# A change to a kernel

A Trainium2 kernel in Tile. Each change is traced through the code before it is run; then its result is given, and at the end why.

## The inputs

The reference program's inputs, by name, type and shape:

~~~text
x: float32 [4, 384, 32, 32]
L0_conv_x_proj_weight: float32 [4, 44, 384]
L0_conv_dt_projs_weight: float32 [4, 384, 12]
L0_conv_dt_projs_bias: float32 [4, 384]
L0_conv_A_logs: float32 [1536, 16]
L0_conv_Ds: float32 [1536]
L0_conv_ln_weight: float32 [384]
L0_conv_ln_bias: float32 [384]
L0_ffn_gate_w: float32 [384, 4]
L0_ffn_gate_b: float32 [4]
L0_ffn_w1: float32 [4, 384, 1536]
L0_ffn_b1: float32 [4, 1536]
L0_ffn_w2: float32 [4, 1536, 384]
L0_ffn_b2: float32 [4, 384]
L1_conv_w_qkv: float32 [512, 384]
L1_conv_w_out: float32 [384, 512]
L1_conv_b_out: float32 [384]
L1_ffn_c_fc_1: float32 [1536, 32]
L1_ffn_c_fc_2: float32 [1, 12]
L1_ffn_c_proj_1: float32 [32, 1536]
L1_ffn_c_proj_2: float32 [12, 1]
~~~

## The kernel

This version passes the check below. Parts that the changes do not touch are left out, as marked.

~~~python
from contextlib import ExitStack, nullcontext
import numpy as np
import concourse.bass as bass
import concourse.tile as tile
from concourse import mybir
from concourse.masks import make_identity
F32 = mybir.dt.float32
I32 = mybir.dt.int32
AF = mybir.ActivationFunctionType
ALU = mybir.AluOpType
AX = mybir.AxisListType
PSUM = bass.MemoryType.PSUM
DRAM = bass.MemoryType.DRAM
P = 128
B = 4
D = 384
DC = D // P
HW = 32
L = HW * HW
HF = 512
NH = L // HF
KG = 4
ORDER = (0, 1, 3, 2)
NS = 16
R = 12
XD = R + 2 * NS
NE = 4
TOP = 2
HID = 1536
FC = HID // P
SLOT = 256
NROW = (TOP * L // P + NE - 1) * P
NFULL = TOP * L // SLOT
NHALF = (NROW - NFULL * SLOT) // P
NSLOT = NFULL + NHALF
HEADS = 8
HD = 64
LIMIT = 1e30
INNER = HEADS * HD
MB = L // P
DB = 32
NB = D // DB
NJ = P // DB
NG = NS // NJ
KR = 32
KJ = D // KR
_COLS = [
# ... lines 48 to 51 left out
    ("lnb", DC),
    ("pj2", KJ),
    ("c2", KJ),
]
COL = {}
_at = 0
for _name, _n in _COLS:
# ... lines 59 to 67 stand in the diff
class Room:
    def __init__(self, tc, ctx, name, bufs):
        self.tc, self.name, self.bufs = tc, name, bufs
        self.sb = ctx.enter_context(tc.tile_pool(name=name, bufs=1, reuse_waits="tile"))
    def open_banks(self, ctx, banks):
        self.banks = banks
        self.ps = ctx.enter_context(
            self.tc.tile_pool(name=self.name + "_ps", bufs=1, space=PSUM, reuse_waits="tile")
        )
    def tile(self, shape, tag, name):
        return self.sb.tile(shape, F32, tag=tag, name=name, bufs=self.bufs.get(tag, 1))
    def bank(self, tag, name):
        return self.ps.tile([P, HF], F32, tag=tag, name=name, bufs=self.banks[tag])
    def two(self, name):
        return self.ps.tile([P, 2, HF], F32, tag="s", name=name, bufs=self.banks["s"])
def halves(i):
    return slice(i * HF, (i + 1) * HF)
class Body:
    def __init__(self, ctx, tc, a):
        self.tc, self.nc, self.a = tc, tc.nc, a
        nc = self.nc
        const = ctx.enter_context(tc.tile_pool(name="const", bufs=1))
        self.const = const
        nc.scalar.preload_act_table_set("natural_log_exp_and_others")
        self.cols = const.tile([P, NCOL], F32, tag="cols", name="cols")
        nc.scalar.dma_start(out=self.cols, in_=a["cols"])
        self.ident = const.tile([P, P], F32, tag="ident", name="ident")
        make_identity(nc, self.ident)
        self.ones = const.tile([P, P], F32, tag="ones", name="ones")
        nc.gpsimd.memset(self.ones, 1.0)
        self.eps5 = const.tile([P, 1], F32, tag="eps5", name="eps5")
        nc.gpsimd.memset(self.eps5, 1e-5)
# ... lines 100 to 104 left out
        lo, hi = COL["c2"]
        nc.vector.tensor_reduce(self.c2sum, self.cols[:, lo:hi], AX.X, ALU.add)
    def exp_again(self, ins):
        with self.tc.issue_after(ins), self.tc.high_priority():
            self.nc.scalar.preload_act_table_set("natural_log_exp_and_others")
# ... lines 110 to 112 left out
    def col(self, name, i):
        at = COL[name][0] + i
        return self.cols[:, at : at + 1]
    def layernorm(self, src, dst, eps, psum, work, parts=range(NH)):
        nc = self.nc
        for i in parts:
            sl = halves(i)
            mean = psum.tile([P, HF], F32, tag="ps", name="ln_mean")
# ... lines 121 to 132 left out
            var = psum.tile([P, HF], F32, tag="ps", name="ln_var")
# ... lines 134 to 141 left out
            rows = psum.tile([P, HF], F32, tag="ps", name="ln_rows")
# ... lines 143 to 149 left out
    def scan_layer(self, x1, between):
        nc, tc, a = self.nc, self.tc, self.a
        with ExitStack() as ctx:
            wp = ctx.enter_context(tc.tile_pool(name="s_w", bufs=1))
            work = ctx.enter_context(tc.tile_pool(name="s_work", bufs=1))
            dram = ctx.enter_context(tc.tile_pool(name="s_dram", bufs=3, space=DRAM))
            dap = ctx.enter_context(tc.tile_pool(name="s_da", bufs=2, space=PSUM))
            psum = ctx.enter_context(tc.tile_pool(name="s_ps", bufs=2, space=PSUM))
# ... lines 158 to 160 left out
            lo, hi = COL["alog"]
# ... lines 162 to 164 left out
            lo, hi = COL["ds"]
# ... lines 166 to 183 left out
            def finish(b, y, i):
                self.layernorm(y, y, self.eps5, psum, work, parts=[i])
                for c in range(DC):
                    ins = nc.scalar.activation(
# ... lines 188 to 190 left out
                    rows = slice(c * P, (c + 1) * P)
# ... lines 192 to 225 left out
                    acc = psum.tile([P, HF], F32, tag="ps", name="acc")
# ... lines 227 to 248 left out
    def project(self, unit, u, wx, work, dram, psum, made):
# ... lines 250 to 253 left out
        def part(c):
# ... lines 255 to 259 left out
        def k2(name, shape=(P, HF)):
# ... lines 261 to 263 left out
        ps = psum.tile([P, HF], F32, tag="ps", name="xd_ps")
# ... lines 265 to 270 left out
        rows = dram.tile([2 * NS, HF], F32, tag="rows", name="rows")
# ... lines 272 to 285 left out
            ps = psum.tile([P, HF], F32, tag="ps", name="dt_ps")
# ... lines 287 to 309 left out
        for c in range(DC):
# ... lines 311 to 318 left out
            rows = slice(c * P, (c + 1) * P)
# ... lines 320 to 325 left out
            ins = nc.sync.dma_start(out=dd[1, rows, :], in_=du).ins
        made.append(ins)
    def chunk(self, unit, first, c, fed, carry, nega, sel, acc, work, dap):
        nc = self.nc
        b, k, i = unit
        bcs, dd, _ = fed
        dtr = []
        for q in range(NJ // 2):
            pair = []
            at = c * P + q * 2 * DB
# ... lines 336 to 347 left out
        for g in range(NG):
            bc = bcs[g]
            out = []
            for q in range(NJ // 2):
# ... lines 352 to 356 left out
                at = ((c * 2 + q) * NG + g) * 2
                for j in range(2):
# ... lines 359 to 370 left out
                    if q == 1:
                        if first:
                            nc.vector.tensor_copy(hold, h[:, last : last + 1])
                        dve = nc.vector.tensor_mul(bx[:, j, :], h, cg).ins
                if q == 0:
                    if first:
                        for j in range(2):
                            nc.vector.tensor_copy(
                                carry[:, at + j : at + j + 1], bx[:, j, last : last + 1]
                            )
                    pool = nc.gpsimd.tensor_mul(
                        bx, bx, cg.unsqueeze(1).to_broadcast([P, 2, HF])
                    ).ins
                out.append(bx)
            for q in range(NJ // 2):
                for j in range(2):
                    lo = (2 * q + j) * DB
                    nc.tensor.matmul(
                        acc[lo : lo + DB, :], sel, out[q][:, j, :],
# ... lines 390 to 392 left out
            yield
    def open_tail(self, ctx):
        nc, tc, a = self.nc, self.tc, self.a
        self.dram = ctx.enter_context(tc.tile_pool(name="t_dram", bufs=1, space=DRAM))
        self.x2 = [
            self.dram.tile([L, D], F32, tag=f"x2_{b}", name=f"x2_{b}") for b in range(B)
        ]
        self.sums = self.const.tile(
            [P, B, HEADS // 2, MB * 2, NH], F32, tag="sums", name="sums"
        )
        return Room(tc, ctx, "t", NARROW)
# ... lines 404 to 422 stand in the diff
        top = room.tile([P, 1], "top", "top")
        nc.vector.tensor_reduce(
            top, self.sums.rearrange("p b t m i -> p (b t m i)"), AX.X, ALU.max
        )
        ps = room.bank("p", "top_ps")
        nc.tensor.matmul(ps[:1, :P], top, self.ident, start=True, stop=True)
        nc.vector.tensor_reduce(top[:1, :], ps[:1, :P], AX.X, ALU.max)
        nc.vector.tensor_scalar(flag, top[:1, :], LIMIT, None, op0=ALU.is_gt)
        return flag
    def tokens(self, b):
# ... lines 433 to 442 stand in the diff
        return mv[:, :, 0], rstd
    def less_mean(self, mean, rstd, room, tag):
        less = room.tile([P, MB], tag, "less")
        ps = room.bank("p", "less_ps")[:, :MB]
        self.nc.scalar.copy(ps, rstd)
        self.nc.vector.scalar_tensor_tensor(less, mean, -1.0, ps, op0=ALU.mult, op1=ALU.mult)
        return less
    def moe_consts(self, room):
# ... lines 451 to 453 left out
        ps = room.bank("p", "wg_ps")
# ... lines 455 to 464 left out
        def count(name, shape, pattern, base=0, channel=0):
            i = wp.tile([P, *shape], I32, tag=name, name=name + "_i")
# ... lines 467 to 470 left out
        before = count("before", [P], [[1, P]], channel=-1)
        nc.vector.tensor_scalar(before, before, 0.0, None, op0=ALU.is_gt)
        self.before = before
# ... lines 474 to 476 left out
        self.full = count("full", [L // P], [[P, L // P]])
        self.slot_at = count("slot_at", [NSLOT], [[1, NSLOT]])
        size = NROW
        self.zero = wp.tile([P, P], F32, tag="zero", name="zero")
        nc.gpsimd.memset(self.zero, 0.0)
        self.rows, self.made = [], []
        for b in range(B):
            self.rows.append(self.dram.tile([size, D], F32, tag=f"rows{b}", name=f"rows{b}"))
            self.made.append(self.dram.tile([size, D], F32, tag=f"made{b}", name=f"made{b}"))
    def clear(self, b):
        nc = self.nc
        self.zeroed = []
        for at in range(0, NROW, P):
            ins = nc.sync.dma_start(
                out=self.rows[b][at : at + P, :].rearrange("p (c d) -> p c d", c=DC),
                in_=self.zero.unsqueeze(1).to_broadcast([P, DC, P]),
            ).ins
            self.depend(ins, self.under_way[b])
            self.zeroed.append(ins)
    def depend(self, later, earlier):
        self.tc.add_manual_dep(
            later, earlier.name,
            mybir.DependencyInfo(mybir.DependencyClass.Sync, mybir.DependencyReason.DATA),
            reason="order",
# ... lines 501 to 508 stand in the diff
        st = room.tile([P, MB, 6], "r_st", "st")
        mv = room.tile([P, MB, 2], "r_mv", "mv")
        rstd = room.tile([P, MB], "r_rstd", "rstd")
        sc = room.tile([P, MB, NE], "sc", "sc")
        for m in [*range(MB // 2, MB, 2), *range(0, MB // 2, 2)]:
            x = room.tile([P, DC, 2 * P], "k4", "x")
            nc.sync.dma_start(out=x, in_=src[:, :, m * P : (m + 2) * P])
            xt = room.tile([P, 2, D], "k4", "xt")
            both = room.two("tt_ps") if b == 0 else None
            for o in range(2):
                ps = room.bank("p", "tt_ps") if both is None else both[:, o, :]
                cols = slice(o * P, (o + 1) * P)
                for c in range(DC):
                    nc.tensor.transpose(ps[:, c * P : (c + 1) * P], x[:, c, cols], self.ident)
                for c in range(DC):
                    nc.tensor.matmul(
                        ps[:, D : D + NE], x[:, c, cols], self.wg[:, c, :],
                        start=(c == 0), stop=(c == DC - 1),
                    )
                if both is None:
                    nc.scalar.copy(xt[:, o, :], ps[:, :D])
                    nc.vector.tensor_copy(sc[:, m + o, :], ps[:, D : D + NE])
            if both is not None:
                nc.scalar.copy(xt, both[:, :, :D])
                nc.vector.tensor_copy(sc[:, m : m + 2, :], both[:, :, D : D + NE])
            for o in range(2):
# ... lines 535 to 545 stand in the diff
                xt = room.tile([P, 2, D], "k4", "xt")
                nc.sync.dma_start(out=xt, in_=self.tokens(b)[:, m : m + 2, :])
            nc.scalar.activation(
                xt[:, m % 2, :], xt[:, m % 2, :], AF.Identity,
                bias=less[:, m : m + 1], scale=rstd[:, m : m + 1],
            )
            for k in range(TOP):
                put = nc.gpsimd.indirect_dma_start(
                    out=self.rows[b][:, :],
                    out_offset=bass.IndirectOffsetOnAxis(ap=pos[:, k, m : m + 1], axis=0),
                    in_=xt[:, m % 2, :], in_offset=None,
                ).ins
                for other in placed:
                    self.tc.declare_no_dep(put, other, reason="rows of different tokens")
# ... lines 560 to 570 stand in the diff
            used_up[0] = lo + int(np.prod(shape[1:]))
            letters = "abcd"[: len(shape) - 1]
            return area[:, lo : used_up[0]].rearrange(
                f"p ({' '.join(letters)}) -> p {' '.join(letters)}",
                **dict(zip(letters, shape[1:])),
            )
        def over(v):
            return v.unsqueeze(2).to_broadcast([P, nt, NE])
        red, prob = small([P, nt]), small([P, nt, NE])
# ... lines 580 to 586 left out
        shape = [P, nt, NE, NE]
        mine = sc.unsqueeze(3).to_broadcast(shape)
        other = prob.unsqueeze(2).to_broadcast(shape)
        above = room.tile(shape, "g_above", "g_above")
        same = small(shape)
        nc.vector.tensor_tensor(above, other, mine, op=ALU.is_gt)
        nc.vector.tensor_tensor(same, other, mine, op=ALU.is_equal)
        nc.vector.tensor_mul(same, same, self.lower.unsqueeze(1).to_broadcast(shape))
        nc.vector.tensor_add(above, above, same)
        rank = room.tile([P, nt, NE], "g_rank", "g_rank")
        number = small([P, nt, NE])
        nc.vector.tensor_reduce(number, above, AX.X, ALU.add)
        chosen = small([P, TOP, nt, NE])
        for k in range(TOP):
            nc.vector.tensor_scalar(chosen[:, k], number, float(k), None, op0=ALU.is_equal)
        nc.vector.tensor_scalar(rank, number, float(TOP), None, op0=ALU.is_lt)
        nc.vector.tensor_mul(prob, prob, rank)
        nc.vector.tensor_reduce(red, prob, AX.X, ALU.add)
        nc.vector.tensor_scalar_add(red, red, 1e-9)
# ... lines 606 to 613 stand in the diff
        cnt = small([P, 2, nt, NE])
        nc.vector.tensor_copy(cnt.rearrange("p t m e -> p (t m e)"), ps[:, : 2 * n])
        run = room.tile([P, nt, NE], "g_run", "g_run")
        nc.vector.memset(run[:, 0, :], 0.0)
        for m in range(nt - 1):
            nc.vector.tensor_add(run[:, m + 1, :], run[:, m, :], cnt[:, 1, m, :])
        total = small([P, NE])
        nc.vector.tensor_add(total, run[:, nt - 1, :], cnt[:, 1, nt - 1, :])
        ns = nt * P // P
        need = room.tile([P, NE, ns], "g_need", "g_need")
        nc.vector.tensor_tensor(
            need, total.unsqueeze(2).to_broadcast([P, NE, ns]),
            self.full[:, :ns].unsqueeze(1).to_broadcast([P, NE, ns]), op=ALU.is_gt,
        )
        used = small([P, 2, NE])
# ... lines 629 to 639 left out
        more = room.tile([P, 1], "g_more", "g_more")
        nc.vector.tensor_scalar(more, pairs[:, NE:], float(NFULL), None, op0=ALU.is_gt)
        at = cnt[:, 0]
        nc.vector.tensor_add(at, at, run[:, :nt, :])
        full, back = room.tile([P, NE], "g_full", "g_full"), small([P, NE])
# ... lines 645 to 659 left out
        ends = room.tile([P, nt, NE], "g_ends", "g_ends")
# ... lines 661 to 668 left out
        row = room.tile([P, nt, NE], "g_row", "g_row")
        nc.vector.tensor_add(row, at, ends)
        pick = room.tile([P, 2, TOP, nt, NE], "g_pick", "g_pick")
        both = [P, TOP, nt, NE]
        nc.vector.tensor_mul(pick[:, 0], chosen, row.unsqueeze(1).to_broadcast(both))
        nc.vector.tensor_mul(pick[:, 1], chosen, sc.unsqueeze(1).to_broadcast(both))
        picked = small([P, 2, TOP, nt])
# ... lines 676 to 679 left out
        pos = room.sb.tile([P, TOP, nt], I32, tag="g_pos", name="g_pos", bufs=2)
        nc.vector.tensor_copy(pos, picked[:, 0])
        def later(n, before, name):
            flags = room.tile([P, n, NE - 1], "g_" + name, "g_" + name)
            nc.vector.tensor_tensor(
                flags, self.slot_at[:, :n].unsqueeze(2).to_broadcast([P, n, NE - 1]),
                before[:, 1:NE].unsqueeze(1).to_broadcast([P, n, NE - 1]), op=ALU.is_ge,
# ... lines 687 to 694 left out
        nc.vector.tensor_sub(
            half[:, 1, :2], ef[:, NFULL : NFULL + 1].to_broadcast([P, 2]), half[:, 0, :2]
        )
        nc.vector.tensor_sub(half[:, 1, 2:], half[:, 0, : NHALF - 2], half[:, 0, 2:])
        nc.vector.scalar_tensor_tensor(
            ef[:, NFULL:], half[:, 1], more, half[:, 0], op0=ALU.mult, op1=ALU.add
        )
        expert = room.sb.tile([P, NSLOT], I32, tag="g_expert", name="g_expert", bufs=2)
        nc.vector.tensor_copy(expert, ef)
# ... lines 704 to 710 stand in the diff
        nw = 4
        wf = FC // nw
        def fetch(s):
            e = nc.values_load(
                expert[0:1, s : s + 1], engines=[mybir.EngineType.SP], min_val=0, max_val=NE - 1
            )
            one = bass.ds(e, 1)
            bb = room.tile([P, FC + D], "bb", "bb")
            nc.sync.dma_start(out=bb, in_=a["bb"][one].rearrange("e p x -> (e p) x"))
            w1, w2 = [], []
            for q in range(nw):
                w = room.tile([P, DC, wf * P], "kw", "w1")
# ... lines 723 to 727 left out
                w1.append(w)
            for q in range(nw):
                w = room.tile([P, wf, D], "kw", "w2")
# ... lines 731 to 735 left out
                w2.append(w)
            return w1, w2, bb
# ... lines 738 to 740 left out
        def gather(s):
            at, size = extent(s)
            xs = room.tile([P, size // P, D], "k4", "xs")
            got = nc.sync.dma_start(
                out=xs, in_=rows[at : at + size, :].rearrange("(t p) d -> p t d", p=P)
            ).ins
            for put in placed:
                self.depend(got, put)
            xc = room.tile([P, DC, size], "k4", "xc")
            ps = room.two("xc_ps").rearrange("p o (r l) -> p (o r) l", l=size)
            for c in range(DC):
                for t in range(size // P):
                    nc.tensor.transpose(
                        ps[:, c, t * P : (t + 1) * P], xs[:, t, c * P : (c + 1) * P], self.ident
                    )
# ... lines 756 to 765 stand in the diff
                    ps = room.two("h_ps").rearrange("p o (r l) -> p (o r) l", l=size)
                else:
                    ps = room.bank("p", "h_ps").rearrange("p (r l) -> p r l", l=size)
                two = not two
                n = ps.shape[1]
                for r in range(n):
                    for c in range(DC):
                        nc.tensor.matmul(
                            ps[:, r, :], w1[(f + r) // wf][:, c, (f + r) % wf * P : ((f + r) % wf + 1) * P],
                            xc[:, c, :], start=(c == 0), stop=(c == DC - 1),
                        )
                for r in range(n):
                    nc.scalar.activation(
# ... lines 779 to 785 stand in the diff
            for t in range(size // P):
                out = room.bank("o", "y_ps")
                for f in range(FC):
                    nc.tensor.matmul(
                        out[:, :D], hs[:, f, t * P : (t + 1) * P], w2[f // wf][:, f % wf, :],
# ... lines 791 to 803 stand in the diff
            d = room.tile([P, MB, P], "k4", "diag")
            nc.gpsimd.tensor_mul(
                d, self.ident.unsqueeze(1).to_broadcast([P, MB, P]),
                gate[:, k, :].unsqueeze(2).to_broadcast([P, MB, P]),
            )
            diag.append(d)
        got = []
        for m in range(MB):
            got.append(room.tile([P, TOP, D], "kw", "got"))
            for k in range(TOP):
                nc.gpsimd.indirect_dma_start(
                    out=got[m][:, k, :], out_offset=None, in_=self.made[b][:, :],
                    in_offset=bass.IndirectOffsetOnAxis(ap=pos[:, k, m : m + 1], axis=0),
                )
        for m in range(0, MB, 2):
            ps = room.two("w_ps")
            for o in range(2):
                for k in range(TOP):
                    nc.tensor.matmul(
                        ps[:, o, :D], diag[k][:, m + o, :], got[m + o][:, k, :],
                        start=(k == 0), stop=(k == TOP - 1),
                    )
            nc.vector.tensor_add(xt[:, m : m + 2, :], xt[:, m : m + 2, :], ps[:, :, :D])
        nc.sync.dma_start(out=self.tokens(b), in_=xt)
        return xt, [got[m][:, 0, :] for m in range(MB)]
    def prologue(self, xt, xn, room):
        nc = self.nc
        mean, rstd = self.stats(xt, self.eps6, room)
        less = self.less_mean(mean, rstd, room, "less")
        for m in range(MB):
# ... lines 834 to 840 stand in the diff
                nc.tensor.transpose(
                    ps[:, m // 4, m % 4 * P : (m % 4 + 1) * P], xn[m][:, c * P : (c + 1) * P],
                    self.ident,
# ... lines 844 to 850 stand in the diff
            nc.sync.dma_start(
                out=wq, in_=a["wqkv"][:, t * P : (t + 1) * P].rearrange("(c p) e -> p c e", p=P)
            )
            w = room.tile([P, L], "kw", "w")
            for i in range(NH):
                ps = room.bank("p", "w_ps")
                for c in range(DC):
                    nc.tensor.matmul(
                        ps, wq[:, c, :], xc[:, c, halves(i)], start=(c == 0), stop=(c == DC - 1)
                    )
                nc.scalar.copy(w[:, halves(i)], ps)
            vt = room.tile([P, MB, P], "kw", "vt")
            for i in range(NH):
                ps = room.bank("p", "v_ps")
                for j in range(HF // P):
                    m = i * (HF // P) + j
                    nc.tensor.transpose(
                        ps[:, j * P : (j + 1) * P], w[:, m * P : (m + 1) * P], self.ident
                    )
                nc.scalar.copy(
                    vt[:, i * (HF // P) : (i + 1) * (HF // P), :].rearrange("p m e -> p (m e)"), ps
                )
            return w, vt
        def scores(t, w, i, j):
            ex = room.tile([P, 2, HF], "k4", "ex")
            ps = room.two("s_ps")
            for o in range(2):
                rows = slice(o * HD, (o + 1) * HD)
                nc.tensor.matmul(
                    ps[:, o, :], w[rows, j * P : (j + 1) * P], w[rows, halves(i)],
                    start=True, stop=True,
                )
            for o in range(2):
                ins = nc.scalar.activation(
                    ex[:, o, :], ps[:, o, :], AF.Exp, scale=HD**-0.5,
                    accum_out=sums[:, t, 2 * j + o, i : i + 1],
                ).ins
            return ex, ins
        def divide(t, att):
            inv = room.tile([P, 2 * MB], "inv", "inv")
            nc.vector.tensor_reduce(inv, sums[:, t], AX.X, ALU.add)
            nc.vector.reciprocal(inv, inv)
            ps = room.bank("p", "inv_ps")
            nc.tensor.matmul(ps[: 2 * MB, :P], inv, self.ident, start=True, stop=True)
            rows = room.tile([2 * MB, P], "inv_rows", "inv_rows")
            nc.vector.tensor_copy(rows, ps[: 2 * MB, :P])
            for i in range(NH):
                ps = room.bank("p", "bc_ps")
                for j in range(HF // P):
                    m = i * (HF // P) + j
                    for o in range(2):
                        at = 2 * m + o
                        nc.tensor.matmul(
                            ps[o * HD : (o + 1) * HD, j * P : (j + 1) * P],
                            self.ident[: 2 * MB, at : at + 1].to_broadcast([2 * MB, HD]),
                            rows, start=True, stop=True,
                        )
                nc.vector.tensor_mul(att[:, halves(i)], att[:, halves(i)], ps)
        steps = [(t, i, j) for t in range(HEADS // 2) for i in range(NH) for j in range(MB)]
# ... lines 910 to 916 stand in the diff
                if t + 1 < HEADS // 2:
                    made.append(project(t + 1))
            if n + 1 < len(steps):
                t2, i2, j2 = steps[n + 1]
                ahead = scores(t2, made[t2][0], i2, j2)
            if j == 0:
                out = room.bank("o", "o_acc")
            for o in range(2):
                cols = slice(o * HD, (o + 1) * HD)
                ins = nc.tensor.matmul(
                    out[cols, :], made[t][1][:, j, cols], ex[:, o, :],
                    start=(j == 0), stop=(j == MB - 1),
                ).ins
                if o == 0:
                    self.depend(ins, last)
            if j == MB - 1:
# ... lines 933 to 950 stand in the diff
        lo, hi = COL["pj2"]
        nc.vector.tensor_mul(
# ... lines 953 to 1018 stand in the diff
            for c in range(DC):
                ps = room.bank("p", "fo_ps")
                for j in range(HF // P):
                    cols = slice(j * P, (j + 1) * P)
                    nc.tensor.matmul(
                        ps[:, cols], pj2[:, c * P : (c + 1) * P], y[:, cols],
# ... lines 1025 to 1031 stand in the diff
                nc.scalar.copy(o, ps)
                nc.sync.dma_start(out=a["out"][b][c * P : (c + 1) * P, halves(i)], in_=o)
    def second_layer_exact(self):
        nc, tc, a = self.nc, self.tc, self.a
        with ExitStack() as ctx:
            wp = ctx.enter_context(tc.tile_pool(name="e_w", bufs=1))
            work = ctx.enter_context(tc.tile_pool(name="e_work", bufs=2))
            self.wqkv = wp.tile([P, DC, INNER], F32, tag="wqkv", name="wqkv")
            nc.sync.dma_start(out=self.wqkv, in_=a["wqkv"].rearrange("(c p) e -> p c e", p=P))
            vt = wp.tile([P, MB, HEADS // 2, 2, P], F32, tag="vt", name="vt")
            nc.gpsimd.memset(vt[:, :, :, 0, HD:], 1.0)
            nc.gpsimd.memset(vt[:, :, :, 1, :HD], 1.0)
            self.vt = vt
            for b in range(B):
                xc = work.tile([P, DC, L], F32, tag="xc", name="xc", bufs=1)
                att = work.tile([P, HEADS // 2, L], F32, tag="att", name="att", bufs=1)
# ... lines 1048 to 1054 stand in the diff
                with ExitStack() as part:
                    psum = part.enter_context(tc.tile_pool(name=f"e{b}_a", bufs=2, space=PSUM))
                    self.attention_exact(xc, att, work, psum)
                with ExitStack() as part:
                    room = Room(tc, part, f"e{b}_", EXACT)
                    room.open_banks(part, NARROW_BANKS)
                    self.last_layers(b, [att[:, t, :] for t in range(HEADS // 2)], room)
    def attention_exact(self, xn, att, work, psum):
        nc, wqkv, vt = self.nc, self.wqkv, self.vt
        for m in range(MB):
# ... lines 1065 to 1070 left out
            nc.scalar.copy(vt[:, m, :, 0, :HD], ps[:, :, 0, :])
            nc.vector.tensor_copy(vt[:, m, :, 1, HD:], ps[:, :, 1, :])
        def project(t):
            wk = [work.tile([HD + 1, L], F32, tag="wk", name="wk", bufs=3) for _ in range(2)]
            wq = [work.tile([HD + 1, L], F32, tag="wq", name="wq", bufs=3) for _ in range(2)]
            for o in range(2):
                nc.gpsimd.memset(wk[o][HD:, :], 1.0)
            for i in range(NH):
                ps = psum.tile([P, HF], F32, tag="p", name="w_ps")
                for c in range(DC):
                    nc.tensor.matmul(
                        ps, wqkv[:, c, t * P : (t + 1) * P], xn[:, c, halves(i)],
                        start=(c == 0), stop=(c == DC - 1),
                    )
                for o in range(2):
                    rows = ps[o * HD : (o + 1) * HD, :]
# ... lines 1087 to 1089 left out
        def maxima(wk, wq):
# ... lines 1091 to 1099 left out
            for i in range(NH):
                ps = psum.tile([P, HF], F32, tag="p", name="row_ps")
                for j in range(HF // P):
                    at = i * (HF // P) + j
# ... lines 1104 to 1108 left out
        def weigh(h, wk, wq):
# ... lines 1110 to 1117 left out
                ex = work.tile([P, L], F32, tag="k4", name="ex", bufs=8)
# ... lines 1119 to 1121 left out
            for j in range(MB):
# ... lines 1123 to 1125 left out
                for i in range(NH):
                    nc.tensor.matmul(
                        out[:, halves(i)], vt[:, j, h // 2, h % 2, :], ex[:, halves(i)],
                        start=(j == 0), stop=(j == MB - 1),
                    )
            own = slice(0, HD) if h % 2 == 0 else slice(HD, P)
            sums = slice(HD, P) if h % 2 == 0 else slice(0, HD)
            inv = work.tile([P, L], F32, tag="inv", name="inv", bufs=1)
            nc.vector.reciprocal(inv[own, :], out[sums, :])
            nc.vector.tensor_mul(att[own, h // 2, :], out[own, :], inv[own, :])
        pending = None
        for t in range(HEADS // 2):
            for o, (wk, wq) in enumerate(project(t)):
                maxima(wk, wq)
                if pending is not None:
# ... lines 1141 to 1143 left out
def build(nc, a):
    with tile.TileContext(nc, schedule_with_timeline_sim=True) as tc, ExitStack() as ctx:
        body = Body(ctx, tc, a)
        dram = ctx.enter_context(tc.tile_pool(name="x1", bufs=1, space=DRAM))
        x1 = [dram.tile([D, L], F32, tag=f"x1_{b}", name=f"x1_{b}") for b in range(B)]
        with ExitStack() as tail:
            room = body.open_tail(tail)
            def between(b):
                if b > 0:
                    body.tail_batch(b - 1, x1, room)
            with ExitStack() as banks:
                room.open_banks(banks, NARROW_BANKS)
# ... lines 1156 to 1166 stand in the diff
            body.second_layer_exact()
def layouts(inputs):
    i = {k: np.asarray(v) for k, v in inputs.items()}
    def vec(v, lead):
        return np.moveaxis(v.reshape(*lead, P, -1), len(lead), 0).reshape(P, -1)
    packed = {
        "alog": np.ascontiguousarray(
# ... lines 1174 to 1179 left out
        "pj2": np.broadcast_to(i["L1_ffn_c_proj_2"].reshape(1, -1), (P, KJ)),
        "c2": np.broadcast_to(i["L1_ffn_c_fc_2"].reshape(1, -1), (P, KJ)),
    }
    eye = np.repeat(np.eye(KR, dtype=np.float32), KJ, axis=0)
    nq = P // KR
    wout = i["L1_conv_w_out"].T.reshape(INNER // P, P, D)
    fc1 = i["L1_ffn_c_fc_1"].T
    arrays = {
        "x": i["x"].reshape(B, D, L),
        "cols": np.concatenate([packed[n] for n, _ in _COLS], axis=1),
# ... lines 1190 to 1194 left out
        "w2": i["L0_ffn_w2"].reshape(NE, FC, P, D).transpose(0, 2, 1, 3),
        "bb": np.concatenate(
# ... lines 1197 to 1204 left out
        "wb": np.concatenate(
            [
                wout[-1],
                np.broadcast_to(np.tile(i["L1_ffn_c_fc_2"].reshape(-1), KR), (P, D)),
# ... lines 1209 to 1212 left out
        "wc": np.concatenate(
            [
                fc1.reshape(KR, FC // nq, nq, P).transpose(2, 0, 1, 3).reshape(P, -1),
                i["L1_ffn_c_proj_1"].T.reshape(FC, P, KR).transpose(1, 0, 2).reshape(P, -1),
                np.tile(eye.T, (nq, 1)),
# ... lines 1218 to 1235 left out
~~~

## The check

Each version is built for the chip and then run in the instruction-level simulator with its race detector on. The run must end, and the outputs must be finite and agree with the reference within bounds. A version can fail by a data race, a semaphore race, a deadlock, NaN or inf, wrong values, a read of memory that it has not written, or a refusal by the build. The simulator fills memory that was never written with NaN and refuses most reads of bytes that still belong to an earlier tile. Tile gives a tile its slot at its first write; tiles of one tag take their slots in the order in which the code first writes them, while other ready work may be reordered; a deadlock over slots is found when the kernel is built.

## Change 1, to the kernel above

~~~diff
--- before.py
+++ after.py
@@ -59,9 +59,9 @@
     COL[_name] = (_at, _at + _n)
     _at += _n
 NCOL = _at
-NARROW = {"kw": 8, "k12": 2, "k4": 5, "got": 1, "bb": 2}
-WIDE = {"kw": 10, "k12": 3, "k4": 4, "got": 2, "bb": 2}
-EXACT = {"kw": 4, "k12": 2, "k4": 4, "got": 2}
+NARROW = {"kw": 8, "hs": 1, "kb": 1, "k4": 5, "got": 1, "bb": 2}
+WIDE = {"kw": 10, "hs": 2, "kb": 1, "k4": 4, "got": 2, "bb": 2}
+EXACT = {"kw": 4, "hs": 2, "kb": 1, "k4": 4, "got": 2}
 FORWARD = 20000
 NARROW_BANKS = {"s": 1, "o": 1, "p": 1}
 WIDE_BANKS = {"s": 2, "o": 2, "p": 2}
@@ -404,19 +404,19 @@
     def tail_batch(self, b, x1, room):
         if b == 0:
             self.moe_consts(room)
-            self.route(b, x1, room)
+            self.ffn = []
+            for _ in self.route(b, x1, room):
+                pass
         xc = self.first_layer(b, room)
-        self.second_layer(b, xc, room, lambda: b + 2 < B and self.route(b + 1, x1, room))
+        beside = self.route(b + 1, x1, room) if b + 2 < B else iter(())
+        att = self.attention(xc, self.sums[:, b], room, beside)
+        with self.tc.high_priority(offset=FORWARD):
+            self.ffn = self.mix(b, att, room)
     def first_layer(self, b, room):
-        self.experts(b, self.slots, room)
+        self.experts(b, self.slots, room, self.ffn)
         with self.tc.high_priority(offset=FORWARD):
             xt, xn = self.combine(b, *self.place, room)
             return self.prologue(xt, xn, room)
-    def second_layer(self, b, xc, room, between):
-        att = self.attention(xc, self.sums[:, b], room)
-        between()
-        with self.tc.high_priority(offset=FORWARD):
-            self.last_layers(b, att, room)
     def overflow(self, room):
         nc = self.nc
         flag = self.const.tile([1, 1], I32, tag="flag", name="flag")
@@ -433,10 +433,11 @@
         return self.x2[b].rearrange("(m p) d -> p m d", p=P)
     def stats(self, xt, eps, room):
         nc = self.nc
-        st = room.tile([P, MB, 6], "st", "st")
-        mv = room.tile([P, MB, 2], "mv", "mv")
-        rstd = room.tile([P, MB], "rstd", "rstd")
-        for m in range(MB):
+        n = xt.shape[1]
+        st = room.tile([P, n, 6], "st", "st")
+        mv = room.tile([P, n, 2], "mv", "mv")
+        rstd = room.tile([P, n], "rstd", "rstd")
+        for m in range(n):
             nc.vector.bn_stats(st[:, m, :], xt[:, m, :])
             nc.vector.bn_aggr(mv[:, m, :], st[:, m, :])
         self.inverse_root(rstd, mv[:, :, 1], eps)
@@ -501,8 +502,12 @@
         )
     def route(self, b, x1, room):
         self.clear(b)
-        with self.tc.high_priority(offset=FORWARD):
-            self.place, self.slots = self.spread(b, x1, room)
+        parts = self.spread(b, x1, room)
+        while True:
+            with self.tc.high_priority(offset=FORWARD):
+                if next(parts, self) is self:
+                    return
+            yield
     def spread(self, b, x1, room):
         nc = self.nc
         src = x1[b].rearrange("(c p) l -> p c l", p=P)
@@ -535,11 +540,13 @@
                 nc.vector.bn_stats(st[:, m + o, :], xt[:, o, :])
                 nc.vector.bn_aggr(mv[:, m + o, :], st[:, m + o, :])
             nc.sync.dma_start(out=self.tokens(b)[:, m : m + 2, :], in_=xt)
+            yield
         self.inverse_root(rstd, mv[:, :, 1], self.eps5)
         nc.vector.tensor_mul(sc, sc, rstd.unsqueeze(2).to_broadcast([P, MB, NE]))
         nc.vector.tensor_add(sc, sc, self.bg.unsqueeze(1).to_broadcast([P, MB, NE]))
         less = self.less_mean(mv[:, :, 0], rstd, room, "r_less")
         pos, gate, expert = self.places(sc, room)
+        yield
         placed = []
         for m in range(MB):
             if m % 2 == 0:
@@ -560,11 +567,12 @@
                 for other in self.zeroed:
                     self.depend(put, other)
                 placed.append(put)
-        return (pos, gate), (expert, placed)
+            yield
+        self.place, self.slots = (pos, gate), (expert, placed)
     def places(self, sc, room):
         nc = self.nc
         nt = MB
-        area = room.bank("o", "places")
+        area = room.bank("p", "places")
         used_up = [0]
         def small(shape):
             lo = used_up[0]
@@ -606,8 +614,8 @@
         part = room.tile([P, nt], "g_red", "g_red")
         nc.vector.reciprocal(part, red)
         nc.vector.tensor_mul(sc, prob, over(part))
-        ps = room.bank("p", "cnt_ps")
         n = nt * NE
+        ps = small([P, 2 * n])
         flat = rank.rearrange("p m e -> p (m e)")
         nc.tensor.matmul(ps[:, :n], self.before, flat, start=True, stop=True)
         nc.tensor.matmul(ps[:, n : 2 * n], self.ones, flat, start=True, stop=True)
@@ -704,7 +712,7 @@
         weight = room.tile([P, TOP, nt], "g_weight", "g_weight")
         nc.vector.tensor_copy(weight, picked[:, 1])
         return pos, weight, expert
-    def experts(self, b, routed, room):
+    def experts(self, b, routed, room, beside):
         nc, a = self.nc, self.a
         rows, made = self.rows[b], self.made[b]
         expert, placed = routed
@@ -756,10 +764,12 @@
             nc.vector.tensor_copy(xc, ps[:, :DC, :])
             return xc
         weights, xc = fetch(0), gather(0)
+        beside = iter(beside)
         for s in range(NSLOT):
             w1, w2, bb = weights
+            piece = next(beside, iter(()))
             at, size = extent(s)
-            hs = room.tile([P, FC, size], "k12", "hs")
+            hs = room.tile([P, FC, size], "hs", "hs")
             f, two = 0, True
             while f < FC:
                 if two:
@@ -779,7 +789,12 @@
                         hs[:, f + r, :], ps[:, r, :], AF.Identity, bias=bb[:, f + r : f + r + 1]
                     )
                 f += n
-            self.exp_again(nc.scalar.activation(hs, hs, AF.Gelu).ins)
+            inner = next(piece, [])
+            ins = nc.scalar.activation(hs, hs, AF.Gelu).ins
+            for part in inner:
+                with self.tc.issue_after(ins), self.tc.high_priority():
+                    ins = nc.scalar.activation(part, part, AF.Gelu).ins
+            self.exp_again(ins)
             if s + 1 < NSLOT:
                 weights, xc = fetch(s + 1), gather(s + 1)
             y = room.tile([P, size // P, D], "k4", "y")
@@ -791,13 +806,14 @@
                         start=(f == 0), stop=(f == FC - 1),
                     )
                 nc.vector.tensor_add(y[:, t, :], out[:, :D], bb[:, FC:])
+            next(piece, None)
             queue = nc.sync if s + 1 < NSLOT else nc.scalar
             queue.dma_start(
                 out=made[at : at + size, :].rearrange("(t p) d -> p t d", p=P), in_=y
             )
     def combine(self, b, pos, gate, room):
         nc = self.nc
-        xt = room.tile([P, MB, D], "k12", "xt")
+        xt = room.tile([P, MB, D], "kb", "xt")
         nc.sync.dma_start(out=xt, in_=self.tokens(b))
         diag = []
         for k in range(TOP):
@@ -834,7 +850,7 @@
             nc.scalar.activation(
                 xn[m], xt[:, m, :], AF.Identity, bias=less[:, m : m + 1], scale=rstd[:, m : m + 1]
             )
-        xc = room.tile([P, DC, L], "k12", "xc")
+        xc = room.tile([P, DC, L], "hs", "xc")
         for c in range(DC):
             ps = room.two("tc_ps")
             for m in range(MB):
@@ -844,7 +860,7 @@
                 )
             nc.scalar.copy(xc[:, c, :], ps.rearrange("p o l -> p (o l)"))
         return xc
-    def attention(self, xc, sums, room):
+    def attention(self, xc, sums, room, beside=()):
         nc, a = self.nc, self.a
         def project(t):
             wq = room.tile([P, DC, P], "got", "wqkv")
@@ -910,7 +926,10 @@
         made = [project(0)]
         ahead = scores(0, made[0][0], 0, 0)
         atts = []
+        beside = iter(beside)
         for n, (t, i, j) in enumerate(steps):
+            if 2 * n >= len(steps) and n % 2 == 0:
+                next(beside, None)
             ex, last = ahead
             if i == 0 and j == 0:
                 atts.append(room.tile([P, L], "kw", "att"))
@@ -933,18 +952,23 @@
                 nc.scalar.copy(atts[t][:, halves(i)], out)
                 if i == NH - 1:
                     divide(t, atts[t])
+        for _ in beside:
+            pass
         return atts
-    def last_layers(self, b, att, room):
+    def open_last(self, b, room):
         nc, a = self.nc, self.a
-        nq = P // KR
         nt = INNER // P
         wa = room.tile([P, nt - 1, D], "kw", "wa")
         nc.sync.dma_start(out=wa, in_=a["wa"].rearrange("p (t d) -> p t d", d=D))
         wb = room.tile([P, 3, D], "kw", "wb")
         nc.sync.dma_start(out=wb, in_=a["wb"].rearrange("p (t d) -> p t d", d=D))
-        wc = room.tile([P, 3, D], "kw", "wc")
-        nc.sync.dma_start(out=wc, in_=a["wc"].rearrange("p (t d) -> p t d", d=D))
-        c2, bout = wb[:, 1, :], wb[:, 2, :]
+        xt = room.tile([P, MB, D], "kb", "xt")
+        nc.sync.dma_start(out=xt, in_=self.tokens(b))
+        nc.gpsimd.tensor_add(xt, xt, wb[:, 2, :].unsqueeze(1).to_broadcast([P, MB, D]))
+        return wa, wb, xt
+    def inner_weights(self, wc):
+        nc = self.nc
+        nc.sync.dma_start(out=wc, in_=self.a["wc"].rearrange("p (t d) -> p t d", d=D))
         fc1 = wc[:, 0, :].rearrange("p (q m) -> p q m", m=P)
         pj1 = wc[:, 1, :].rearrange("p (f r) -> p f r", r=KR)
         pj2 = wc[:, 2, :]
@@ -953,66 +977,121 @@
             pj2.rearrange("p (r j) -> p r j", j=KJ), pj2.rearrange("p (r j) -> p r j", j=KJ),
             self.cols[:, lo:hi].unsqueeze(1).to_broadcast([P, KR, KJ]),
         )
-        xt = room.tile([P, MB, D], "k12", "xt")
-        nc.sync.dma_start(out=xt, in_=self.tokens(b))
-        nc.gpsimd.tensor_add(xt, xt, bout.unsqueeze(1).to_broadcast([P, MB, D]))
-        zt = room.tile([P, MB, KR], "zt", "zt")
-        for m in range(0, MB, 2):
+        return fc1, pj1, pj2
+    def outward(self, att, wa, wb, xt, ms, room):
+        nc = self.nc
+        nq, nt, n = P // KR, INNER // P, len(ms)
+        zt = room.tile([P, n, KR], "zt", "zt")
+        for at in range(0, n, 2):
             ps = room.two("o_ps")
             for o in range(2):
+                m = ms[at + o]
                 for t in range(nt):
                     w = wa[:, t, :] if t < nt - 1 else wb[:, 0, :]
                     nc.tensor.matmul(
-                        ps[:, o, :D], att[t][:, (m + o) * P : (m + o + 1) * P], w,
+                        ps[:, o, :D], att[t][:, m * P : (m + 1) * P], w,
                         start=(t == 0), stop=(t == nt - 1),
                     )
-            pair = xt[:, m : m + 2, :]
+            pair = xt[:, ms[at] : ms[at] + 2, :]
             nc.vector.tensor_add(pair, pair, ps[:, :, :D])
-            nc.vector.tensor_mul(ps[:, :, :D], pair, c2.unsqueeze(1).to_broadcast([P, 2, D]))
+            nc.vector.tensor_mul(
+                ps[:, :, :D], pair, wb[:, 1, :].unsqueeze(1).to_broadcast([P, 2, D])
+            )
             for o in range(2):
                 nc.vector.tensor_reduce(
-                    zt[:, m + o, :], ps[:, o, :D].rearrange("p (r j) -> p r j", j=KJ),
+                    zt[:, at + o, :], ps[:, o, :D].rearrange("p (r j) -> p r j", j=KJ),
                     AX.X, ALU.add,
                 )
-        mean, rstd = self.stats(xt, self.eps5, room)
-        shift = room.tile([P, MB], "shift", "shift")
+        mean, rstd = self.stats(xt[:, ms[0] : ms[-1] + 1, :], self.eps5, room)
+        shift = room.tile([P, n], "shift", "shift")
         nc.vector.tensor_scalar(shift, mean, self.c2sum, None, op0=ALU.mult)
-        nc.vector.tensor_sub(zt, zt, shift.unsqueeze(2).to_broadcast([P, MB, KR]))
-        z4 = room.tile([P, MB, nq, KR], "k4", "z4")
+        nc.vector.tensor_sub(zt, zt, shift.unsqueeze(2).to_broadcast([P, n, KR]))
+        z4 = room.tile([P, n, nq, KR], "k4", "z4")
         for r in range(nq):
             nc.vector.tensor_mul(
-                z4[:, :, r, :], zt, rstd.unsqueeze(2).to_broadcast([P, MB, KR])
-            )
-        z = room.tile([P, L], "k4", "z")
-        ps = room.two("z_ps")
-        for m in range(MB):
+                z4[:, :, r, :], zt, rstd.unsqueeze(2).to_broadcast([P, n, KR])
+            )
+        return z4
+    def turn(self, z4, z, room):
+        nc = self.nc
+        n = z4.shape[1]
+        ps = room.two("z_ps").rearrange("p o l -> p (o l)")
+        for m in range(n):
             nc.tensor.transpose(
-                ps[:, m // 4, m % 4 * P : (m % 4 + 1) * P],
-                z4[:, m].rearrange("p r k -> p (r k)"), self.ident,
-            )
-        nc.vector.tensor_copy(z, ps.rearrange("p o l -> p (o l)"))
-        ng = 6
-        def hidden(i, at):
-            hs = room.tile([P, ng, HF], "k12", "hs")
-            for f in range(at, at + ng, 2):
-                ps = room.two("h_ps")
-                for o in range(2):
-                    rows = slice((f + o) % nq * KR, ((f + o) % nq + 1) * KR)
-                    nc.tensor.matmul(
-                        ps[:, o, :], fc1[rows, (f + o) // nq, :], z[rows, halves(i)],
-                        start=True, stop=True,
-                    )
-                nc.scalar.copy(hs[:, f - at : f - at + 2, :], ps)
-            self.exp_again(nc.scalar.activation(hs, hs, AF.Gelu).ins)
-            return hs
+                ps[:, m * P : (m + 1) * P], z4[:, m].rearrange("p r k -> p (r k)"), self.ident
+            )
+        nc.vector.tensor_copy(z, ps[:, : n * P])
+    def mix(self, b, att, room):
+        nc, a = self.nc, self.a
+        nq = P // KR
+        wa, wb, xt = self.open_last(b, room)
+        z4 = self.outward(att, wa, wb, xt, list(range(MB)), room)
+        nc.sync.dma_start(out=self.tokens(b), in_=xt)
+        rest = room.tile([P, MB * D], "kb", "rest")
+        ends = np.cumsum([0, 3 * D, L, P, D, D])
+        wc, z, fy, o, xm = (rest[:, lo:hi] for lo, hi in zip(ends, ends[1:]))
+        fc1, pj1, pj2 = self.inner_weights(wc.rearrange("p (t d) -> p t d", d=D))
+        self.turn(z4, z, room)
+        def piece(m):
+            cols = slice(m * P, (m + 1) * P)
+            nc.sync.dma_start(out=xm, in_=self.tokens(b)[:, m, :])
+            inner = []
+            for lo, hi in ((0, 8), (8, FC)):
+                ps = room.two("h_ps") if hi - lo == 8 else room.bank("p", "h_ps").unsqueeze(1)
+                ps = ps.rearrange("p o (r l) -> p (o r) l", l=P)
+                hs = room.tile([P, hi - lo, P], "k4", "hs")
+                for f in range(lo, hi):
+                    rows = slice(f % nq * KR, (f % nq + 1) * KR)
+                    nc.tensor.matmul(
+                        ps[:, f - lo, :], fc1[rows, f // nq, :], z[rows, cols], start=True, stop=True
+                    )
+                nc.scalar.copy(hs, ps)
+                inner.append(hs)
+            yield inner
+            out = room.bank("p", "f_acc")[:, :P]
+            for f in range(FC):
+                nc.tensor.matmul(
+                    out[f % nq * KR : (f % nq + 1) * KR, :], pj1[:, f, :],
+                    inner[f // 8][:, f % 8, :], start=(f < nq), stop=(f >= FC - nq),
+                )
+            nc.vector.tensor_copy(fy, out)
+            ps = room.bank("p", "fo_ps")[:, :D]
+            for c in range(DC):
+                at = slice(c * P, (c + 1) * P)
+                nc.tensor.matmul(ps[:, at], pj2[:, at], fy, start=True, stop=False)
+                nc.tensor.matmul(ps[:, at], xm[:, at], self.ident, start=False, stop=True)
+            nc.scalar.copy(o, ps)
+            nc.sync.dma_start(
+                out=a["out"][b].rearrange("(c p) l -> p c l", p=P)[:, :, cols],
+                in_=o.rearrange("p (c l) -> p c l", l=P),
+            )
+            yield
+        return [piece(m) for m in range(MB)]
+    def last_layers(self, b, att, room):
+        nc, a = self.nc, self.a
+        nq = P // KR
+        wa, wb, xt = self.open_last(b, room)
+        wc = room.tile([P, 3, D], "kw", "wc")
+        fc1, pj1, pj2 = self.inner_weights(wc)
         for i in range(NH):
+            ms = list(range(i * MB // NH, (i + 1) * MB // NH))
+            z = room.tile([P, HF], "k4", "z")
+            self.turn(self.outward(att, wa, wb, xt, ms, room), z, room)
             out = room.bank("o", "f_acc")
-            for at in range(0, FC, ng):
-                hs = hidden(i, at)
-                for f in range(at, at + ng):
-                    nc.tensor.matmul(
-                        out[f % nq * KR : (f % nq + 1) * KR, :], pj1[:, f, :], hs[:, f - at, :],
-                        start=(f < nq), stop=(f >= FC - nq),
+            for at in range(0, FC, nq):
+                hs = room.tile([P, nq, HF], "hs", "hs")
+                for o in range(0, nq, 2):
+                    ps = room.two("h_ps")
+                    for r in range(o, o + 2):
+                        rows = slice(r * KR, (r + 1) * KR)
+                        nc.tensor.matmul(
+                            ps[:, r - o, :], fc1[rows, at // nq, :], z[rows, :], start=True, stop=True
+                        )
+                    nc.scalar.activation(hs[:, o : o + 2, :], ps, AF.Gelu)
+                for r in range(nq):
+                    nc.tensor.matmul(
+                        out[r * KR : (r + 1) * KR, :], pj1[:, at + r, :], hs[:, r, :],
+                        start=(at == 0), stop=(at + nq == FC),
                     )
             y = room.tile([P, HF], "k4", "fy")
             nc.vector.tensor_copy(y, out)
@@ -1025,7 +1104,7 @@
                         start=True, stop=False,
                     )
                     nc.tensor.matmul(
-                        ps[:, cols], xt[:, i * (HF // P) + j, c * P : (c + 1) * P], self.ident,
+                        ps[:, cols], xt[:, ms[j], c * P : (c + 1) * P], self.ident,
                         start=False, stop=True,
                     )
                 o = room.tile([P, HF], "k4", "out")
@@ -1048,7 +1127,7 @@
                 with ExitStack() as part:
                     room = Room(tc, part, f"e{b}", EXACT)
                     room.open_banks(part, NARROW_BANKS)
-                    xt = room.tile([P, MB, D], "k12", "xt")
+                    xt = room.tile([P, MB, D], "kb", "xt")
                     nc.sync.dma_start(out=xt, in_=self.tokens(b))
                     xn = [xt[:, m, :] for m in range(MB)]
                     nc.vector.tensor_copy(xc, self.prologue(xt, xn, room))
@@ -1156,11 +1235,14 @@
                 body.scan_layer(x1, between)
                 wide = Room(tc, tail, "w", WIDE)
                 wide.open_banks(banks, NARROW_BANKS)
-                body.route(B - 1, x1, wide)
+                for _ in body.route(B - 1, x1, wide):
+                    pass
                 xc = body.first_layer(B - 1, wide)
             with ExitStack() as banks:
                 wide.open_banks(banks, WIDE_BANKS)
-                body.second_layer(B - 1, xc, wide, lambda: None)
+                att = body.attention(xc, body.sums[:, B - 1], wide)
+                with tc.high_priority(offset=FORWARD):
+                    body.last_layers(B - 1, att, wide)
                 flag = body.overflow(wide)
         over = nc.values_load(flag[0:1, 0:1], min_val=0, max_val=1)
         with tc.If(over > 0):
~~~

### Trace

1. Hunks in order.
- Pool sizes: tag `k12` splits into `hs` and `kb`.
- `tail_batch`: routing of batch b+1 becomes a generator run inside attention; the last layers of b become `mix`, whose feed-forward pieces run inside the experts of b+1.
- `stats`: takes its block count from `xt`.
- `route`/`spread`: yields are added, and `self.place`, `self.slots` are set at the end.
- `places`: `area` moves from bank `o` to bank `p`; `cnt_ps` becomes a part of `area`.
- `experts`: runs one piece per slot; its `hs` takes tag `hs`.
- `combine`/`prologue`: tags `kb`, `hs`.
- `attention`: calls `next(beside, None)`.
- `last_layers`: split into `open_last`, `inner_weights`, `outward`, `turn`, `mix`, and a rewritten `last_layers`.
- Exact path and `build`: tag names and generator calls.

2. Space. `k12` tiles were 12 KiB (12·256·4, or 8·384·4). Narrow: 2 become 1+1. Wide: 3 become 2+1. Exact: 2 become 2+1, so up to 12 KiB more in the prologue room; in the last-layers room `hs` is [P, 4, 512] = 8 KiB and the other tiles shrink (`z` halves). Narrow and wide are unchanged, and the exact growth is small.

3. Does `rest` fit its cuts? `ends` = cumsum of 0, 1152, 1024, 128, 384, 384, ending at 3072 = MB·D. It fits exactly.

4. Does the one `kb` slot deadlock? Order of first writes in the narrow room: `xt` of `combine(b)`, `xt` of `open_last`, `rest`, then `xt` of `combine(b+1)`. The first is last read by the tokens DMA and the normalisation. The second ends with `nc.sync.dma_start(out=self.tokens(b), in_=xt)` and `outward`, both written before `rest`. `rest` is last read by piece 7. `NSLOT` = 8+3 = 11 slots and there are 8 pieces, so all pieces are traced in slots 0 to 7, before `combine(b+1)`. For batch 3, `combine` uses the wide room. No cycle.

5. Do 5 narrow `k4` slots suffice in slot s? First writes: `xc(s)`, piece `hs` (0..8), piece `hs` (8..12), `xs(s+1)`, `xc(s+1)`, `y`. `xc(s)` ends with the h matmuls, and `xs` ends with the transposes. At `y` the live tiles are two `hs`, `xc(s+1)` and `y`: four. In attention, two `ex` plus `x` and `xt` make four. `kw` in `mix`: four `att`, the last `w` and `vt`, `wa`, `wb` make eight. These counts close.

6. Bank `p` is single. Can `area` meet another `p` tile while live? `less_mean` takes its bank earlier and its last read is the `scalar_tensor_tensor`. `places` holds no yield, and its results `pos`, `weight`, `expert` are SBUF tiles. In the printed lines the only other bank, `cnt_ps`, is gone. Attention's `out` stays in `o`, which `area` has now left. Nothing printed blocks.

7. Room in `area`, 512 floats: `red` 8, `prob` 32, `same` 128, `number` 32, `chosen` 64, new `ps` 64, `cnt` 64, `total` 4, `used` 8, `back` 4, `picked` 32: 440. Further cuts in left-out lines cannot be counted, so this stays open. The two count matmuls use `start=True` in a bank that holds vector data; the Trainium skill's PSUM page states that such a matmul clears bits and not data, so `prob` and `chosen` survive. `tensor_copy(cnt, ps)` has one PSUM input, which is legal.

8. Generators. Calls begin at n = 32 and come on even n: 16 calls. `spread` yields 4 + 1 + 8 = 13 times, and the final loop drains the rest. `self.place` and `self.slots` are set before `first_layer(b+1)` reads them. Each `high_priority` opens and closes inside one `next`.

9. The piece, line by line. `fc1[rows, f // nq, :]` with `rows = slice(f % nq * KR, ...)`, KR = 32, nq = 4, against `z[rows, cols]`. The output is `ps[:, f - lo, :]`, 128 columns on all 128 partitions.
   - First trip, lo = 0: `ps` is the two-bank tile viewed as [P, 8, 128], each bank holding 4·128 = 512 columns.
   - f=0: SBUF partitions 0–31, bank 0, columns 0–127.
   - f=1: partitions 32–63, bank 0, columns 128–255.
   - f=2: partitions 64–95, bank 0, columns 256–383.
   - f=3: partitions 96–127, bank 0, columns 384–511.
   - f=4..7 repeat this in bank 1. Last trip, lo = 8: f=8..11 use partitions 0, 32, 64, 96, all in the one bank of `room.bank("p", "h_ps")`.

10. Does anything separate these four writes? The operands start at partitions 0, 32, 64, 96, so each matmul is a different row tile, and each output covers all four quadrants of one bank. The Trainium skill's TensorE page says matmuls in distinct row groups run concurrently, starting about 4 ns apart. The PSUM page says two row tiles may not access one bank at the same time, that disjoint columns do not help, and that software must order them; at 4 or more fp32 columns the collision was measured. Here it is 128 columns.
   Does Tile order them? Both writers are on the tensor engine, so they get queue order only, which is not enough across row tiles. No semaphore, other engine or slot turnover lies between f=0 and f=1: all four go to one tile, and `nc.scalar.copy(hs, ps)` follows only after the loop. The conflict is real.

11. Was this pattern there before? The removed `hidden` wrote `ps[:, o, :]` with 512 columns, so each bank saw one row tile, and `nc.scalar.copy` freed the pair before the next. The new `last_layers` keeps that shape: `ps[:, r - o, :]`, one bank per row tile. Attention's `scores` also gives each row half its own bank. The `pj1` matmuls use all 128 rows and differ only in column tile, so they share a bank lawfully. The fault is confined to `piece`.

12. Remaining places. `fy`, `o`, `xm` are reused by successive pieces through tracked tiles. `f_acc` is copied to `fy` before `fo_ps` takes bank `p`. In `f_acc`, `start=(f < nq)` opens each quadrant once. `mix` overwrites `self.tokens(b)`, which `second_layer_exact` reads as its own input; that gives wrong values for batches 0 to 2, but only under `tc.If(over > 0)`, so it ranks below.

13. Weighing. Slot order, sizes and generator counts close on the printed lines; the room in `area` rests partly on unseen lines. The row-tile collision in `piece` is traced on every run, from slot 0 of batch 1's experts, with no ordering between the writes. The exact-path overwrite is conditional. The forecast is that the build goes through and the run is stopped by a PSUM bank conflict between the `fc1` matmuls of one piece.

Verdict before the run: it fails with a data race (chance of passing: 14 in 100).

### Result

The version failed with a data race.

~~~text
PsumBankConflict: PSUM bank conflict (core 0): PE WRITE(h_ps_14704) and the earlier PE WRITE(h_ps_14704) both use PSUM bank 1, partitions 0-31, and nothing orders them: the earlier instruction is PE instruction #2542 and engine PE is only synchronized with PE instructions through #2528. PSUM collision: two Tensor Engine matmuls from different row tiles (stationary operands at SBUF partitions 0 and 32, tiling mode 32x128) write the same PSUM bank quadrant (partitions 0-127 and 0-127) without ordering. The PE array runs different row tiles of one tiling mode concurrently; on trn2 this is NRT error 1004 (PSUM_COLLISION) at 4 or more fp32 columns per matmul and silently wrong sums at 1-2 columns.
Prior Instruction I-14706 :  PE Matmult wait:S[Activation_49]>=1693 out=[dt.float32@h_ps_14704_set:[[1024, 128], [1, 128]]] in=[dt.float32@rest_10803_set+1152:[[3072, 32], [1, 128]], dt.float32@rest_10803_set:[[3072, 32], [1, 128]]] start_tensor_calc=True stop_tensor_calc=True tile_size=(32, 128) tile_position=(0, 0) 
Current Instruction I-14707 :  PE Matmult out=[dt.float32@h_ps_14704_set+128:[[1024, 128], [1, 128]]] in=[dt.float32@rest_10803_set+99456:[[3072, 32], [1, 128]], dt.float32@rest_10803_set+98304:[[3072, 32], [1, 128]]] start_tensor_calc=True stop_tensor_calc=True tile_size=(32, 128) tile_position=(32, 0) 
~~~

## Trying a fix

Steps 9 to 11 found this: I-14706 and I-14707 are f=0 and f=1 of `piece`, row tiles 0 and 32 in bank 1 of `h_ps_14704`. A repair must give each bank one row tile until `nc.scalar.copy`. Step 12's `self.tokens(b)` overwrite is mended too.

~~~diff
--- before.py
+++ after.py
@@ -1027,5 +1027,7 @@
         wa, wb, xt = self.open_last(b, room)
         z4 = self.outward(att, wa, wb, xt, list(range(MB)), room)
-        nc.sync.dma_start(out=self.tokens(b), in_=xt)
+        mid = self.dram.tile([L, D], F32, tag=f"mid{b}", name=f"mid{b}")
+        mid = mid.rearrange("(m p) d -> p m d", p=P)
+        nc.sync.dma_start(out=mid, in_=xt)
         rest = room.tile([P, MB * D], "kb", "rest")
         ends = np.cumsum([0, 3 * D, L, P, D, D])
@@ -1035,15 +1037,16 @@
         def piece(m):
             cols = slice(m * P, (m + 1) * P)
-            nc.sync.dma_start(out=xm, in_=self.tokens(b)[:, m, :])
+            nc.sync.dma_start(out=xm, in_=mid[:, m, :])
             inner = []
-            for lo, hi in ((0, 8), (8, FC)):
-                ps = room.two("h_ps") if hi - lo == 8 else room.bank("p", "h_ps").unsqueeze(1)
-                ps = ps.rearrange("p o (r l) -> p (o r) l", l=P)
-                hs = room.tile([P, hi - lo, P], "k4", "hs")
-                for f in range(lo, hi):
-                    rows = slice(f % nq * KR, (f % nq + 1) * KR)
-                    nc.tensor.matmul(
-                        ps[:, f - lo, :], fc1[rows, f // nq, :], z[rows, cols], start=True, stop=True
-                    )
+            for lo in range(0, nq, 2):
+                ps = room.two("h_ps")[:, :, : FC // nq * P]
+                hs = room.tile([P, 2, FC // nq * P], "k4", "hs")
+                for r in range(lo, lo + 2):
+                    rows = slice(r * KR, (r + 1) * KR)
+                    for k in range(FC // nq):
+                        nc.tensor.matmul(
+                            ps[:, r - lo, k * P : (k + 1) * P], fc1[rows, k, :], z[rows, cols],
+                            start=True, stop=True,
+                        )
                 nc.scalar.copy(hs, ps)
                 inner.append(hs)
@@ -1053,5 +1056,6 @@
                 nc.tensor.matmul(
                     out[f % nq * KR : (f % nq + 1) * KR, :], pj1[:, f, :],
-                    inner[f // 8][:, f % 8, :], start=(f < nq), stop=(f >= FC - nq),
+                    inner[f % nq // 2][:, f % 2, f // nq * P : (f // nq + 1) * P],
+                    start=(f < nq), stop=(f >= FC - nq),
                 )
             nc.vector.tensor_copy(fy, out)
~~~

Each row tile's three products fill 384 columns of its own bank, and the next pair waits for the copy of the last. `k4` still receives two tiles, now 3 KiB each, so slot order holds. The new DRAM tiles take no SBUF and leave the exact path its input. The risk is a second fault that the collision hid, in `places` or in the values of the pieces; the printed lines show none, so a pass is likelier than not. Chance of passing: 80 in 100.

The patched version passed the check.

The run confirms that the patched version as a whole passes; it was not run on a chip. The patch cures the fault: each bank holds one row tile until its copy. The try's "must" is too strict, since a real wait between the row tiles would also order them. Its "bank 1 of `h_ps_14704`" is wrong as a position in the tile: the message's bank 1 is the PSUM bank, and offsets 0 and 128 lie in the tile's first bank, which step 9 calls bank 0. The second group of products now waits for the first copy out of the same bank pair, an overlap given up. What the `mid` hunk does for the exact path is not proven by this run, since nothing shown says that the exact path ran. The printed lines show no other place to mend.

## Why change 1 failed

The PSUM page of the Trainium skill gives the rule that decides the case: different row tiles may not access one bank at the same time, and software must order them. The removed `hidden` kept to it with one 512-column output per bank and a copy before the pair was used again. A chip would be harmed too: page and message both give error 1004 at 4 or more fp32 columns, and each write has 128.

The trace in hindsight. The forecast before the run was right. Steps 9 and 10 decided it. Step 2 is false in "the other tiles shrink": `wa`, `wb`, `wc`, `xt` and `y` keep their shapes in the exact last layers. Step 8 is false in "the final loop drains the rest": 13 yields end at the fourteenth of 16 calls, so nothing remains. Steps 6 and 7 lean partly on left-out lines of `places`; the pass of the patched version settles the slot, space and bank doubts as far as the check sees. Step 12's second fault is real in the code: in the failing version `mix` overwrites `self.tokens(b)`, which `second_layer_exact` reads. The patched version writes `mid` instead; no run shows what either form does to the results of the exact path.

To carry over. When a change packs several small matmuls into one PSUM bank, list the start partition of each one's operands: writes from different row tiles of one tiling mode to one bank and quadrant need separate banks, a real wait or an explicit drain, since TensorE queue order is not enough.
